# A change to a kernel

A Trainium2 kernel in raw Bass. Each change is traced through the code before it is run; then its result is given, and at the end why.

## The inputs

From the reference program:

~~~python
kernel_name = 'mk_gps_d2_gnn_r8_6b84e8'
~~~

The reference program's inputs, by name, type and shape:

~~~text
x: float32 [1250, 768]
src: int32 [20000]
dst: int32 [20000]
L0_gnn_W: float32 [64, 64]
L0_gnn_attn_l: float32 [1, 12, 64]
L0_gnn_attn_r: float32 [1, 12, 64]
L0_gnn_W_res: float32 [64, 64]
L0_mix_w_qkv: float32 [768, 2304]
L0_mix_w_proj: float32 [768, 768]
L0_mix_b_proj: float32 [768]
L0_ffn_router_w: float32 [8, 768]
L0_ffn_router_b: float32 [8]
L0_ffn_expert_w: float32 [8, 768, 768]
L0_ffn_expert_b: float32 [8, 768]
L1_gnn_W1: float32 [768, 768]
L1_gnn_b1: float32 [768]
L1_gnn_W2: float32 [768, 768]
L1_gnn_b2: float32 [768]
L1_mix_w_qkv: float32 [768, 2304]
L1_mix_w_proj: float32 [768, 768]
L1_mix_b_proj: float32 [768]
L1_ffn_Wg: float32 [8, 768]
L1_ffn_bg: float32 [8]
L1_ffn_W1: float32 [8, 768, 384]
L1_ffn_b1: float32 [8, 384]
L1_ffn_W2: float32 [8, 384, 768]
L1_ffn_b2: float32 [8, 768]
~~~

## The kernel

This version passes the check below. Parts that the changes do not touch are left out, as marked.

~~~python
import concourse.bass as bass
from concourse import mybir
F32 = mybir.dt.float32
FR = mybir.dt.float32r
BF16 = mybir.dt.bfloat16
F16 = mybir.dt.float16
I32 = mybir.dt.int32
U32 = mybir.dt.uint32
ALU = mybir.AluOpType
ACT = mybir.ActivationFunctionType
AX = mybir.AxisListType
P = 128
N = 1250
NT, T = 10, 125
C = 768
KC = C // P
E = 20000
ET = E // T
H, D = 12, 64
NP = H // 2
DW = D + 1
AR = 44
RCH = [(0, 313), (313, 313), (626, 312), (938, 312)]
NE = 8
FH = 384
KT = NT * 2
ET_MAX = (2 * N + NE * (P - 1)) // P
ET_MAX += ET_MAX % 2
ETC = ET_MAX + 2
CH = [(0, 418), (418, 416), (834, 416)]
XNB = 3
LN_AT = {L: L * NT for L in range(4)}
PA = 112
XGROUPS = [(0, 2), (2, 6), (6, 10)]
HC = C // 2
LN_EPS = 1e-5
SLOPE = 0.2
TINY = 1e-37
LOWEST = -3e38
ROUND_P = float(3 << 29)
SLOTS = 4
WSLOTS = 4
RSLOTS = 3
DCH = [(0, 4), (4, 4), (8, 2)]
UNITS = [(c, p) for c in range(len(DCH)) for p in range(NP)]
LATE = DCH[-1][0]
LN1_IN = {(c + 1) * NP + 1 + i: DCH[c][0] + i for c in range(len(DCH) - 1) for i in range(DCH[c][1])}
LG_AT = 384
DMAX = 4 * T
QC = [(o, 250) for o in range(0, N, 250)]
YB = {1: 4, 3: 7}
class Jobs:
    def __init__(self):
        self.owner, self.at = [], {}
    def add(self, name, owners):
        self.at[name] = len(self.owner)
        self.owner += owners
    def filled(self, m):
        return sum(o is not None for o in self.owner[:m + 1])
    def emptied(self, who, m):
        return sum(o == who for o in self.owner[:m + 1])
# ... lines 62 to 118 left out
def graph_transformer(nc, xn_d, y_d, x, src, dst, gW, gWT, gWresT, attnT, w0, wp0, bp0, rwT, rb, ewT, eb,
                      W1, b1c, W2, b2, w1, wp1, bp1, fgT, fbg, fW1, fb1, fW2, fb2, out):
    J = plan_jobs()
    cursor = [(nc.sbuf_base + 63) // 32 * 32]
    def sb(name, shape, dt=F32):
        n = 1
        for s in shape[1:]:
            n *= s
        n *= 2 if dt in (BF16, F16) else 4
        t = nc.alloc_sbuf_tensor_at(name, shape, dt, offset=cursor[0])
        cursor[0] += (n + 31) // 32 * 32
        return t[:]
    PS = nc.alloc_psum_tensor("PS", [P, 8, 512], F32)[:]
    X = sb("X", [T, NT, C])
    xt_base = cursor[0]
    XT = sb("XT", [P, KC, N])
    at_base = cursor[0]
    AT = sb("AT", [T, NT, N], FR)
# ... lines 137 to 145 left out
    U = sb("U", [T, NT, H])
# ... lines 147 to 151 left out
    io128 = sb("io128", [T, P], BF16)
    before = sb("before", [T, T], BF16)
# ... lines 154 to 156 left out
    IDXA = sb("IDXA", [T, KT], U32)
    GW = sb("GW", [T, 2, NT])
    RWS = sb("RWS", [P, 2, KC, NE])
    RBI = sb("RBI", [T, 2, NE])
    LG = sb("LG", [T, NT, NE])
    DT = sb("DT", [T, NT])
    base = cursor[0]
    top = nc.sbuf_usable_end // 32 * 32
    cursor[0] = top - XNB * C * 4
    XN = sb("XN", [T, XNB, C])
    cursor[0] = top - XNB * C * 4
    ARW = sb("ARW", [AR, N])
    cursor[0] = top - XNB * C * 4
    pref_i = sb("pref_i", [T, NE], I32)
    pcol_i = sb("pcol_i", [P, 1], I32)
    k128_i = sb("k128_i", [T, 32], I32)
    tq_i = sb("tq_i", [T, NT], I32)
    io128_i = sb("io128_i", [T, P], I32)
    cursor[0] = top - XNB * C * 4 - 8192
    EI = sb("EI", [80, 4, T], I32)
    EF = sb("EF", [80, 4, T])
    ES = sb("ES", [T, 2, ET])
    wide = sb("wide", [D, P])
    attn_sb = sb("attn_sb", [D, 2 * H])
    vv = sb("vv", [P, 2 * H])
    vz = sb("vz", [P, KC, AR])
    sel44 = sb("sel44", [H, P])
    gmax = sb("gmax", [H, 5])
    gcol = sb("gcol", [AR, 1])
    assert cursor[0] <= top - XNB * C * 4
    cursor[0] = base
    WS = sb("WS", [P, 2, KC * C])
    small = cursor[0]
    VR = sb("VR", [T, NT, NP, 2, D + 1])
    KVB = sb("KVB", [P, NP, P + 2])
    TK = sb("TK", [T, 2, HC])
    assert cursor[0] <= top - XNB * C * 4 - 8192, cursor[0]
    cursor[0] = small
    QT = sb("QT", [P, KC, N])
    cursor[0] = at_base
    KR = sb("KR", [T, NT, C])
    TQ = sb("TQ", [P, 2, 2, 418])
    BB = sb("BB", [T, C])
    LO = sb("LO", [T, 3, C])
    LD = sb("LD", [T, 2, 2 * 3 * 2])
    assert cursor[0] <= at_base + NT * N * 4
    cursor[0] = base
    RBS1 = sb("RB_1", [T, 2, DMAX])
    cursor[0] = base
    iota_i = sb("iota_i", [P, N], I32)
    iota = sb("iota", [P, N], F16)
    OHS = sb("OHS", [T, SLOTS, N], BF16)
    OHD = sb("OHD", [T, SLOTS, T], BF16)
    zeros = sb("zeros", [T, 512], BF16)
    AROW = sb("AROW", [T, 2, N])
    rb_base = cursor[0]
    RBS = [sb("RB_0", [T, 2, DMAX])]
    F = sb("F", [T, NT, H, DW])
    UT = sb("UT", [P, 2, 2, DMAX])
    assert cursor[0] <= top - XNB * C * 4 - 8192 - 4096, cursor[0]
    cursor[0] = top - XNB * C * 4 - 8192 - 3904
    WBD = sb("WBD", [P, 2 * P])
    gidx = sb("gidx", [80, 2, NT])
    gidx_i = sb("gidx_i", [80, 2, NT], I32)
    tidx = sb("tidx", [80, 2])
    tidx_i = sb("tidx_i", [80, 2], I32)
    mnx = sb("mnx", [80, 2, 2])
    hit = sb("hit", [80, 2, 2, NT])
    rng = sb("rng", [2 * NT, 1])
    span = sb("span", [1, 8, NT])
    table = sb("table", [1, 3, NT], I32)
    turns = sb("turns", [1, NT, ET // SLOTS])
    assert cursor[0] <= top - XNB * C * 4 - 8192
    cursor[0] = base + 5024
    WR = sb("WR", [T, WSLOTS, 2, DMAX])
    RBS += [RBS1, sb("RB_2", [T, 2, DMAX])]
    N1 = sb("N1", [T, 4, P])
    RDN = sb("RDN", [T, 4, 2])
    assert cursor[0] <= rb_base, (cursor[0], rb_base)
    cursor[0] = small
    RS = sb("RS", [T, 10, NT, NE])
    R1 = sb("R1", [T, 8, NT])
    SEL = sb("SEL", [T, NE, NT], BF16)
    SUMS = sb("SUMS", [T, NE, NT], BF16)
    CG = sb("CG", [T, NE, NT])
    EB4 = sb("EB4", [T, 4, NE])
    POS = sb("POS", [T, NT, 2])
    TB = sb("TB", [T, 2, KT])
    TL = sb("TL", [T, KT])
    OHR = sb("OHR", [T, KT, P], BF16)
    OT = sb("OT", [T, KT, ETC])
    TV = sb("TV", [T, KT, 2, ETC], BF16)
    TOKF = sb("TOKF", [P, ETC])
    DROW = sb("DROW", [1, N])
    TOK = sb("TOK", [P, ETC])
    XE = sb("XE", [1, ETC, NE])
    XT1 = sb("XT1", [1, 4, ETC])
    TAB = sb("TAB", [1, 3, ETC], I32)
    IDXF = sb("IDXF", [P, 2])
    IDX = sb("IDX", [P, 2], U32)
    EBB1 = sb("EBB1", [P, NE, C])
    assert cursor[0] <= top - XNB * C * 4
    cursor[0] = xt_base
    XG = sb("XG", [P, 2, C])
    XGT = sb("XGT", [P, 2, KC, P])
    YS = sb("YS", [P, 2, C])
    assert cursor[0] <= at_base
    cursor[0] = at_base
    BH = sb("BH", [P, NE, FH])
    HR = sb("HR", [P, 2, FH])
    HT = sb("HT", [P, FH // P, P])
    EBB3 = sb("EBB3", [P, NE, C])
    assert cursor[0] <= at_base + NT * N * 4
    cursor[0] = small
    QK = sb("QK", [P, KC, N])
    K2 = sb("K2", [P, 2, 418])
    JK = sb("JK", [P, 2, 418])
# ... lines 274 to 276 left out
    cursor[0] = yg_base
    BB1 = sb("BB1", [T, 2, C])
    assert cursor[0] <= top - XNB * C * 4
    cursor[0] = top - XNB * C * 4 - YB[3] * C * 4
    YG3 = sb("YG3", [T, YB[3], C])
    assert cursor[0] <= top - XNB * C * 4
    YG = {1: YG1, 3: YG3}
    cursor[0] = gt_base
    SQQ = sb("SQQ", [P, 2, KC, len(QC)])
    SQK = sb("SQK", [P, 2, KC, 3])
    S4 = sb("S4", [P, 4, KC])
    SC = sb("SC", [P, 6, KC])
    assert cursor[0] <= gt_base + NT * 2 * H * 4
    EBB = {1: EBB1, 3: EBB3}
    cursor[0] = base + KC * C * 4
    HH = sb("HH", [T, 2, NT, C], FR)
    hf_base = cursor[0]
    assert hf_base >= yg_base + 2 * C * 4
    HF = sb("HF", [T, 2, HC])
    TA = sb("TA", [P, 2, 418])
    B1C = sb("B1C", [P, KC])
    assert cursor[0] <= top - 5024, cursor[0]
    cursor[0] = hf_base
    DG = sb("DG", [T, NT, T])
    assert cursor[0] <= top - XNB * C * 4
    cursor[0] = top - 5024
    DB = sb("DB", [P, N])
# ... lines 304 to 308 left out
    pe_filled, act_emptied, dve_emptied = sem("pe_filled"), sem("act_emptied"), sem("dve_emptied")
    ln_var, ln_std, xn_ready = sem("ln_var"), sem("ln_std"), sem("xn_ready")
    wide_ready, edge_f, ranged, table_ready = sem("wide_ready"), sem("edge_f"), sem("ranged"), sem("table_ready")
    oh_ready, oh_free, acc_done, arow_ready, tr_filled, tr_emptied = (sem(s) for s in (
        "oh_ready", "oh_free", "acc_done", "arow_ready", "tr_filled", "tr_emptied"))
    vz_ready, gmax_ready, arw_ready, r_exp, r_out, f_ready = (sem(s) for s in (
        "vz_ready", "gmax_ready", "arw_ready", "r_exp", "r_out", "f_ready"))
    wbd_ready, wbd_zero, iota_done = sem("wbd_ready"), sem("wbd_zero"), sem("iota_done")
# ... lines 317 to 345 left out
    def bank(m):
        return PS[:, m % 8, :]
    def xn_stores(L, b):
        return 32 * (len(range(b, NT, XNB)) * (1 if L == 1 else 2))
    def summed(L, q):
        if L == 1:
            return q + 1
        return min(q + 2, KT) if q % 2 else max(q, 1)
    block_ctx = nc.Block()
    block = block_ctx.__enter__()
    R_ROWS = -(-H * N // C)
    TRR = []
# ... lines 358 to 368 left out
    def arrived(u):
        return 16 * sum(copies[v] for v in range(u + 1) if slot_of[v] == slot_of[u])
# ... lines 371 to 375 left out
    def _(sp):
        def x_group(g):
            t0, t1 = XGROUPS[g]
            xs = x[t0 * T:t1 * T, :].rearrange("(t p) c -> p t c", p=T)
            sp.dma_start(X[0:PA, t0:t1, :], xs[0:PA]).then_inc(x_in[g], 16)
            sp.dma_start(X[PA:T, t0:t1, :], xs[PA:T]).then_inc(x_in[g], 16)
        def load(u):
            kind, e = units[u]
# ... lines 384 to 396 left out
        def unit_left(u):
            sp.wait_ge(pe_filled, J.filled(used[u]))
        def expert_loads(L, u0, u1):
            sp.wait_ge(tab_ready, 1 if L == 1 else 2)
            for e in range(2, NE + (1 if L == 1 else 0)):
                first = nc.sync.value_load(TAB[0:1, 1, e - 1:e], min_val=0, max_val=ET_MAX)
                sp.wait_ge(y_filled[L], first + 1)
                load(u0 + e)
        x_group(0)
# ... lines 406 to 429 left out
        for u, (c, p) in enumerate(UNITS):
# ... lines 431 to 435 left out
            sp.dma_start(RBS[u % RSLOTS][:, :, 0:nt * T],
                         rows_d[2 * p:2 * p + 2, t0 * T:(t0 + nt) * T].partition_broadcast(T)).then_inc(rb_in[u % RSLOTS], 16)
        sp.wait_ge(fin_dve, len(UNITS))
        load(U_EW)
# ... lines 440 to 467 left out
    def _(pool):
        nc.gpsimd.memset(ident, 0.0).then_inc(pool_step, 1)
        pool.wait_ge(pool_step, 1)
        nc.gpsimd.affine_select(out=ident, in_=ident, compare_op=ALU.not_equal, fill=1.0, base=0,
                                pattern=[[-1, P]], channel_multiplier=1).then_inc(consts, 1)
        nc.gpsimd.iota(pref_i, pattern=[[-1, NE]], base=NE, channel_multiplier=0).then_inc(consts, 1)
        nc.gpsimd.iota(pcol_i, pattern=[[1, 1]], base=0, channel_multiplier=1).then_inc(consts, 1)
        nc.gpsimd.iota(k128_i, pattern=[[P, 32]], base=0, channel_multiplier=0).then_inc(consts, 1)
        nc.gpsimd.iota(tq_i, pattern=[[1, NT]], base=0, channel_multiplier=0).then_inc(consts, 1)
        nc.gpsimd.iota(io128_i, pattern=[[1, P]], base=0, channel_multiplier=0).then_inc(consts, 1)
        nc.gpsimd.iota(gidx_i, pattern=[[T, 2], [T, NT]], base=0, channel_multiplier=0).then_inc(consts, 1)
        nc.gpsimd.iota(tidx_i, pattern=[[80, 2]], base=0, channel_multiplier=1).then_inc(consts, 1)
        pool.wait_ge(pe_filled, J.filled(J.at[f"proj0_{NT - 1}"] + 1))
        nc.gpsimd.iota(iota_i, pattern=[[1, N]], base=0, channel_multiplier=0).then_inc(consts, 1)
        pool.wait_ge(w_ready, 2 * NT * len(UNITS))
        for t in range(NT):
            d = AT[:, t, t * T:(t + 1) * T]
            nc.gpsimd.tensor_tensor(d, d.bitcast(F32), ident[0:T, 0:T], ALU.add).then_inc(loops, 1)
        def gather(L, n, b):
            tok = TOK[:, bass.ds(n, 1)]
            nc.gpsimd.tensor_tensor(IDXF[:, b:b + 1], tok, ones[:, 0:1], ALU.mult)
            pool.drain()
            nc.gpsimd.tensor_copy(IDX[:, b:b + 1], IDXF[:, b:b + 1])
            pool.drain()
            fetch(L, b)
        def fetch(L, b):
            nc.gpsimd.indirect_dma_start(out=XG[:, b, :], out_offset=None, in_=xn_d,
                                         in_offset=bass.IndirectOffsetOnAxis(ap=IDX[:, b:b + 1], axis=0)
                                         ).then_inc(xg_in[L][b], 16)
# ... lines 497 to 522 left out
    def _(pe):
        def begin(m):
            for k in range(m - 8, -1, -1):
                if k % 8 == m % 8 and J.owner[k]:
                    pe.wait_ge(act_emptied if J.owner[k] == "act" else dve_emptied, J.emptied(J.owner[k], k))
                    break
            return bank(m)
        def transpose_tile(L, t, m):
            pe.wait_ge(xn_ready, L * NT + t + 1)
            for b in range(2):
                ps = begin(m + b)
                for k in range(3):
                    last = nc.tensor.transpose(ps[:, k * T:(k + 1) * T],
                                               XN[:, t % XNB, (3 * b + k) * P:(3 * b + k + 1) * P], ident[0:T, 0:T])
                last.then_inc(pe_filled, 1)
        def weights(u):
            pe.wait_ge(w_in[slot_of[u]], arrived(u))
            return W3[slot_of[u]]
        def rows(m0, lhsT, w, t, halves=2, last_inc=None):
            for b in range(halves):
                ps = begin(m0 + b)
                for k in range(KC):
                    last = nc.tensor.matmul(ps[0:T, 0:HC], lhsT[:, k, t * T:(t + 1) * T], w[:, k, b * HC:(b + 1) * HC],
                                            start=(k == 0), stop=(k == KC - 1))
                last.then_inc(pe_filled, 1)
        def columns(m0, w, rhs):
            for q in range(KC):
                for c, (o, n) in enumerate(CH):
                    ps = begin(m0 + 3 * q + c)
                    for k in range(KC):
                        last = nc.tensor.matmul(ps[:, 0:n], w[:, k, q * P:(q + 1) * P], rhs[:, k, o:o + n],
                                                start=(k == 0), stop=(k == KC - 1))
                    last.then_inc(pe_filled, 1)
        pe.wait_ge(consts, 1)
        transpose_tile(0, 0, J.at["lnt0_0"])
        for t in range(NT):
# ... lines 559 to 577 left out
            if t == 2:
# ... lines 579 to 582 left out
                ps = begin(J.at["attn_vec"])
                nc.tensor.matmul(ps[:, 0:2 * H], wide, attn_sb, start=True, stop=True).then_inc(pe_filled, 1)
        pe.wait_ge(vz_ready, 1)
        for b in range(2):
# ... lines 587 to 592 left out
            last.then_inc(pe_filled, 1)
        pe.wait_ge(dve_emptied, J.emptied("dve", J.at["kvsum"] - 1))
        pe.wait_ge(act_emptied, J.emptied("act", J.at["kvsum"] - 1))
        for p in range(NP):
# ... lines 597 to 604 left out
        ps = begin(J.at["att_max"])
        nc.tensor.matmul(ps[:, 0:1], sel44, gmax[:, 4:5], start=True, stop=True).then_inc(pe_filled, 1)
        w = weights(2)
        for q in range(KC):
# ... lines 609 to 614 left out
            if q == 1:
# ... lines 616 to 619 left out
                last.then_inc(pe_filled, 1)
        pe.wait_ge(dve_emptied, J.emptied("dve", J.at[f"q0_{KC - 1}"] + 2))
        def linear(t):
            for b in range(2):
                ps = begin(J.at[f"lin{t}"] + b)
                for p in range(3):
                    last = nc.tensor.matmul(ps[0:T, p * (P + 2):(p + 1) * (P + 2)], QT[:, 3 * b + p, t * T:(t + 1) * T],
                                            KVB[:, 3 * b + p, :], start=True, stop=True)
                last.then_inc(pe_filled, 1)
        def turned_rows(t):
            for b in range(2):
                ps = begin(J.at[f"lint{t}"] + b)
                pe.wait_ge(lo_ready, 2 * t + b + 1)
                for k in range(3):
                    last = nc.tensor.transpose(ps[:, k * T:(k + 1) * T], LO[:, t % 3, (3 * b + k) * P:(3 * b + k + 1) * P],
                                               ident[0:T, 0:T])
                last.then_inc(pe_filled, 1)
        def projected(t):
            pe.wait_ge(act_emptied, J.emptied("act", J.at[f"lint{t}"] + 1))
            rows(J.at[f"proj0_{t}"], QT, w, t)
# ... lines 640 to 652 left out
        pe.wait_ge(act_emptied, J.emptied("act", m))
        pe.wait_ge(dve_emptied, J.emptied("dve", m))
        pe.wait_ge(wbd_ready, 64)
        def turn_round(r):
            kind, g, q = TRR[r]
            if r >= 2:
                pe.wait_ge(tr_emptied, r - 1)
            ps = PS[0:T, 6 + r % 2, :]
            if kind == "ft":
                for k in range(3):
                    last = nc.tensor.matmul(ps[:, k * P:(k + 1) * P], XT[:, 3 * q + k, g * T:(g + 1) * T], WBD[:, 0:P],
                                            start=True, stop=True)
            else:
                if q == 0:
                    pe.wait_ge(arow_ready, 3 * (g + 1))
                for k in range(4 * q, min(4 * q + 4, NT)):
                    last = nc.tensor.transpose(ps[:, (k % 4) * T:(k % 4 + 1) * T], AROW[:, g % 2, k * T:(k + 1) * T],
                                               ident[0:T, 0:T])
            last.then_inc(tr_filled, 1)
        round_of = {key: r for r, key in enumerate(TRR)}
        for g in range(NT):
            n = nc.tensor.value_load(table[0:1, 1, g:g + 1], min_val=1, max_val=ET // SLOTS)
            done_before = nc.tensor.value_load(table[0:1, 2, g:g + 1], min_val=0, max_val=ET * NT // SLOTS)
            if g >= 2:
                pe.wait_ge(arow_ready, 3 * (g - 1))
            for c, (o, w) in enumerate(CH):
                nc.tensor.matmul(PS[0:T, 3 * (g % 2) + c, 0:w], zeros[:, 0:T], zeros[:, 0:w], start=True, stop=True)
            for q in range(2):
                turn_round(round_of["ft", g, q])
            with nc.tensor.Fori(0, n) as j:
                u = done_before + j
                for k in range(SLOTS):
                    pe.wait_ge(oh_ready, u * (2 * SLOTS) + 2 * k + 2)
                    for c, (o, w) in enumerate(CH):
                        last = nc.tensor.matmul(PS[0:T, 3 * (g % 2) + c, 0:w], OHD[:, k, :], OHS[:, k, o:o + w],
                                                start=False, stop=True, skip_group_check=True)
                    last.then_inc(oh_free, 1)
            nc.tensor.matmul(PS[0:T, 3 * (g % 2) + 2, 0:16], zeros[:, 0:T], zeros[:, 0:16], start=False, stop=True,
                             skip_group_check=True).then_inc(acc_done, 1)
            if g >= 1:
                for q in range(3):
                    turn_round(round_of["at", g - 1, q])
        for q in range(3):
            turn_round(round_of["at", NT - 1, q])
        pe.wait_ge(tr_emptied, len(TRR))
        pe.wait_ge(f_ready, 1)
        def turned_unit(u):
            c, p = UNITS[u]
            t0, nt = DCH[c]
            if u:
                pe.wait_ge(fin_dve, u)
            for i in range(nt):
                t = t0 + i
# ... lines 706 to 713 left out
        def turned_half(t, b):
            if b == 0:
                pe.wait_ge(xn_ready, LN_AT[1] + t + 1)
                if 0 < t < LATE:
                    pe.wait_ge(lg_emptied, t)
            elif t < LATE:
                pe.wait_ge(tn_emptied, 2 * t + 1)
            ps = PS[:, 7 if t < LATE else 2 * (t - LATE) + b, :]
            for k in range(3):
                last = nc.tensor.transpose(ps[:, k * T:(k + 1) * T],
                                           XN[:, t % XNB, (3 * b + k) * P:(3 * b + k + 1) * P], ident[0:T, 0:T])
            last.then_inc(tn_filled, 1)
        def logits(n, ps, t):
            for k in range(KC):
                last = nc.tensor.matmul(ps, XT[:, k, t * T:(t + 1) * T], RWS[:, n, k, :], start=(k == 0), stop=(k == KC - 1))
            return last
        def logits1(t):
            pe.wait_ge(tn_emptied, 2 * t + 2)
            if t:
                pe.wait_ge(lg_emptied, t)
            logits(0, PS[0:T, 7, LG_AT + t * NE:LG_AT + (t + 1) * NE], t).then_inc(lg_filled, 1)
        for u, (c, p) in enumerate(UNITS):
            n = DCH[c][1] * T
# ... lines 737 to 771 left out
        def route(L):
# ... lines 773 to 777 left out
            nc.tensor.matmul(ps[0:T, 0:n], onesb, SUMS.rearrange("p e t -> p (e t)"), start=False, stop=True)
            nc.tensor.matmul(ps[0:T, n:n + NE], onesb, SUMS[:, :, NT - 1], start=True, stop=True).then_inc(pe_filled, 1)
            ps = begin(J.at[f"tokens{L}"])
            pe.wait_ge(tv_ready, k)
# ... lines 782 to 787 left out
            pe.wait_ge(act_emptied, J.emptied("act", m))
            pe.wait_ge(dve_emptied, J.emptied("dve", m))
        def turn(L, n, a, wait_in):
            pe.wait_ge(xg_in[L][a], wait_in)
# ... lines 792 to 802 left out
        def weights_of(L, n, u0):
            e = nc.tensor.value_load(TAB[0:1, 0, bass.ds(n, 1)], min_val=0, max_val=NE - 1)
            c = copies[u0]
            pe.wait_ge(w_in[0], (e // 2) * (16 * c) + arrived(u0))
            pe.wait_ge(w_in[1], ((e + 1) // 2) * (16 * c) + (arrived(u0 + 1) - 16 * c))
            return e % 2
# ... lines 809 to 811 left out
        def expert0(n, a):
            slot = weights_of(1, n, U_EW)
            pe.wait_ge(xgt_ready[1], n + 2)
            pe.wait_ge(y_free[1], n + 1)
            for b in range(2):
                for k in range(KC):
                    last = nc.tensor.matmul(PS[:, 4 + 2 * a + b, 0:HC], XGT[:, a, k, :],
                                            WS[:, bass.ds(slot, 1), k * C + b * HC:k * C + (b + 1) * HC].rearrange("p a b -> p (a b)"),
                                            start=(k == 0), stop=(k == KC - 1))
            last.then_inc(y_filled[1], 1)
# ... lines 822 to 837 left out
        ps = begin(J.at["deg_cols"])
# ... lines 839 to 864 left out
        w = weights(U_MIX1 + 3)
        pe.wait_ge(dve_emptied, J.emptied("dve", J.at["v1"] + 17))
        for t in range(NT):
            rows(J.at["proj1"] + 2 * t, QK, w, t)
# ... lines 869 to 905 left out
        FC = FH // P
        def hidden(n, a):
            slot = weights_of(3, n, U_FF)
            pe.wait_ge(xgt_ready[3], n + 2)
            if not isinstance(n, int):
                pe.wait_ge(hid_summed[3], n)
            for k in range(KC):
                last = nc.tensor.matmul(PS[:, 2 + a, 0:FH], XGT[:, a, k, :],
                                        WS[:, bass.ds(slot, 1), k * FH:(k + 1) * FH].rearrange("p a b -> p (a b)"),
                                        start=(k == 0), stop=(k == KC - 1))
            last.then_inc(hid_filled[3], 1)
        def turn_hidden(n, a):
            pe.wait_ge(hid_ready[3], n + 1)
            pe.wait_ge(ht_ready[3], n + 1)
            for k in range(FC):
                last = nc.tensor.transpose(PS[:, 4, k * P:(k + 1) * P], HR[:, a, k * P:(k + 1) * P], ident)
            last.then_inc(ht_filled[3], 1)
        def expert1(n, a):
            e = nc.tensor.value_load(TAB[0:1, 0, bass.ds(n, 1)], min_val=0, max_val=NE - 1)
            slot = e % 2
            pe.wait_ge(ht_ready[3], n + 2)
            pe.wait_ge(y_free[3], n + 1)
            for b in range(2):
                for k in range(FC):
                    o = KC * FH + k * C + b * HC
                    last = nc.tensor.matmul(PS[:, 5 + b, 0:HC], HT[:, k, :],
                                            WS[:, bass.ds(slot, 1), o:o + HC].rearrange("p a b -> p (a b)"),
                                            start=(k == 0), stop=(k == FC - 1))
            last.then_inc(y_filled[3], 1)
# ... lines 935 to 947 left out
    def _(act):
        def full(m):
            act.wait_ge(pe_filled, J.filled(m))
            return bank(m)
        def root(L, t):
            act.wait_ge(ln_var, LN_AT[L] + t + 1)
            nc.scalar.activation(std[:, t:t + 1], std[:, t:t + 1], ACT.Sqrt).then_inc(ln_std, 1)
        def turned_tile(L, t):
            for b in range(2):
                ps = full(J.at[f"lnt{L}_{t}"] + b)
                nc.scalar.activation(XT[:, 3 * b:3 * b + 3, t * T:(t + 1) * T],
                                     ps[:, 0:3 * T].rearrange("p (k n) -> p k n", k=3), ACT.Copy).then_inc(act_emptied, 1)
        def lower_exp(tmp, ps, m_sem):
            nc.scalar.activation(tmp, ps, ACT.Relu, scale=-1.0)
            nc.scalar.drain()
            nc.scalar.activation(tmp, tmp, ACT.Exp, scale=-1.0).then_inc(m_sem, 1)
# ... lines 964 to 1018 left out
        round_of = {key: r for r, key in enumerate(TRR)}
# ... lines 1020 to 1034 left out
        def keep_rows(L, t):
            b = t % XNB
            act.wait_ge(xn_ready, L * NT + t + 1)
            act.dma_start(xn_d[t * T:t * T + PA, :], XN[0:PA, b, :]).then_inc(xn_out[b], 16)
            act.dma_start(xn_d[t * T + PA:(t + 1) * T, :], XN[PA:T, b, :]).then_inc(xn_out[b], 16)
        def empty_half(t, b):
            act.wait_ge(tn_filled, 2 * t + b + 1)
            ps = PS[:, 7 if t < LATE else 2 * (t - LATE) + b, :]
            nc.scalar.activation(XT[:, 3 * b:3 * b + 3, t * T:(t + 1) * T],
                                 ps[:, 0:3 * T].rearrange("p (k n) -> p k n", k=3), ACT.Copy).then_inc(tn_emptied, 1)
# ... lines 1045 to 1072 left out
        def route(k):
            act.wait_ge(gexp_in, k)
            nc.scalar.activation(RS[:, 1], RS[:, 0], ACT.Exp).then_inc(gexp_out, 1)
            act.wait_ge(gates_ready, k)
            nc.scalar.activation(TV[:, :, 1, :], OT, ACT.Copy, scale=pcol[0:T, :]).then_inc(tv_ready, 1)
        def columns_of(L, n, a):
            act.wait_ge(turned_n[L], n + 2)
            b0 = 2 * a if L == 1 else 0
            if not isinstance(n, int):
                act.wait_ge(y_filled[L] if L == 1 else hid_filled[L], n)
            for b in range(2):
                nc.scalar.activation(XGT[:, a, 3 * b:3 * b + 3, :], PS[:, b0 + b, 0:3 * P].rearrange("p (k n) -> p k n", k=3),
                                     ACT.Copy)
            nc.scalar.drain().then_inc(xgt_ready[L], 1)
        def store(L, n, a):
            act.wait_ge(y_free[L], n + (3 if L == 1 else 2))
            act.dma_start(y_d[bass.ds(n * P, P), :], YS[:, a, :]).then_inc(ys_out[L][a], 16)
# ... lines 1090 to 1103 left out
        def q1_column(c, q):
            o, n = QC[c]
            ps = full(J.at[f"q1a_{c}"] + q if q < 3 else J.at[f"q1b_{c}"] + q - 3)
            nc.scalar.activation(QK[:, q, o:o + n], ps[:, 0:n], ACT.Copy, accum_out=SQQ[:, 0, q, c:c + 1])
            nc.scalar.activation(JK[:, q % 2, 0:n], ps[:, 0:n], ACT.Square, accum_out=SQQ[:, 1, q, c:c + 1])
            nc.scalar.drain().then_inc(act_emptied, 1)
# ... lines 1110 to 1113 left out
        ps = full(J.at["deg_cols"])
# ... lines 1115 to 1141 left out
        def scaled_rows(name, k):
            for r in range(20):
                t, b = r // 2, r % 2
                ps = full(J.at[name] + r)
                if 20 * k + r >= 2:
                    act.wait_ge(hf_used, 20 * k + r - 1)
                nc.scalar.activation(HF[:, b, :], ps[0:T, 0:HC], ACT.Copy, scale=DT[:, t:t + 1]).then_inc(act_emptied, 1)
                nc.scalar.drain()
                nc.scalar.activation(HH[:, 0, t, b * HC:(b + 1) * HC], HF[:, b, :], ACT.Copy).then_inc(hf_hi, 1)
        scaled_rows("conv1", 0)
        act.wait_ge(misc_in, 16)
        for r in range(18):
            q, c = r // 3, r % 3
            o, n = CH[c]
            act.wait_ge(dve_emptied, J.emptied("dve", J.at["agg1"] + r))
            nc.scalar.activation(XT[:, q, o:o + n], TA[:, r % 2, 0:n], ACT.Relu, bias=B1C[:, q:q + 1]).then_inc(h1_ready, 1)
        scaled_rows("conv2", 1)
# ... lines 1159 to 1173 left out
        def gelu(n, a):
            act.wait_ge(hid_summed[3], n + 2)
            nc.scalar.activation(HR[:, a, :], HR[:, a, :], ACT.Gelu).then_inc(hid_ready[3], 1)
        def hidden_columns(n):
            act.wait_ge(ht_filled[3], n + 2)
            act.wait_ge(y_filled[3], n + 1)
            nc.scalar.activation(HT, PS[:, 4, 0:FH].rearrange("p (k n) -> p k n", k=FH // P), ACT.Copy).then_inc(ht_ready[3], 1)
        columns_of(3, 0, 0)
        columns_of(3, 1, 1)
# ... lines 1183 to 1191 left out
    def _(dve):
        def full(m):
            dve.wait_ge(pe_filled, J.filled(m))
            return bank(m)
        V = nc.vector
# ... lines 1197 to 1223 left out
        def half_stats(t, b):
            V.bn_stats(stats[:, t, 6 * b:6 * b + 6], X[:, t, b * HC:(b + 1) * HC])
        def spread_of(L, t):
            for b in range(2):
                half_stats(t, b)
            V.drain()
            V.bn_aggr(mv[:, t, :], stats[:, t, :])
            V.drain()
            V.tensor_scalar(std[:, t:t + 1], mv[:, t, 1:2], LN_EPS, None, ALU.add).then_inc(ln_var, 1)
        def normal(L, t):
            dve.wait_ge(ln_std, LN_AT[L] + t + 1)
            V.reciprocal(rstd[:, t:t + 1], std[:, t:t + 1])
            V.drain()
            if t >= XNB:
                if L == 1:
                    dve.wait_ge(tn_filled, 2 * (t - XNB) + 2)
                else:
                    dve.wait_ge(pe_filled, J.filled(J.at[f"lnt{L}_{t - XNB}"] + 1))
                if L in (1, 3):
                    b = t % XNB
                    dve.wait_ge(xn_out[b], xn_stores(L, b) - xn_stores(1, b) + 32 * (t // XNB))
            V.tensor_scalar(XN[:, t % XNB, :], X[:, t, :], mv[:, t, 0:1], rstd[:, t:t + 1], ALU.subtract,
                            ALU.mult).then_inc(xn_ready, 1)
        def x_arrived(t):
            for g, (t0, t1) in enumerate(XGROUPS):
                if t == t0:
                    dve.wait_ge(x_in[g], 32)
        for t in range(2):
            x_arrived(t)
            spread_of(0, t)
            normal(0, t)
        for t in range(NT):
            if t + 2 < NT:
                x_arrived(t + 2)
                spread_of(0, t + 2)
                normal(0, t + 2)
            if t == 0:
                dve.wait_ge(e_in, 32)
                V.tensor_copy(EF, EI).then_inc(edge_f, 1)
            if t == 1:
                ps = full(J.at["edges"])
                V.tensor_copy(ES.rearrange("p a b -> p (a b)"), ps[0:T, 0:320]).then_inc(dve_emptied, 1)
                for a in range(2):
                    V.tensor_reduce(mnx[:, 0, a:a + 1], EF[:, 2 + a, :], AX.X, ALU.min)
                    V.tensor_reduce(mnx[:, 1, a:a + 1], EF[:, 2 + a, :], AX.X, ALU.max)
                V.drain()
                for a in range(2):
                    V.tensor_scalar(hit[:, a, 0, :], gidx[:, 0, :], mnx[:, 1, a:a + 1], None, ALU.is_le)
                V.drain()
                for a in range(2):
                    V.scalar_tensor_tensor(out=hit[:, a, 1, :], in0=gidx[:, 1, :], scalar=mnx[:, 0, a:a + 1],
                                           in1=hit[:, a, 0, :], op0=ALU.is_gt, op1=ALU.mult)
                V.drain()
                V.tensor_scalar(mnx[:, 0, :], tidx, -1.0, float(ET), ALU.mult, ALU.add)
                V.tensor_scalar(mnx[:, 1, :], tidx, 1.0, None, ALU.add)
                V.drain()
                for a in range(2):
                    V.tensor_scalar(hit[:, a, 0, :], hit[:, a, 1, :], mnx[:, 0, a:a + 1], None, ALU.mult)
                V.drain()
                for a in range(2):
                    V.tensor_scalar(hit[:, a, 1, :], hit[:, a, 1, :], mnx[:, 1, a:a + 1], None, ALU.mult)
                V.drain().then_inc(ranged, 1)
            if t == 2:
                ps = full(J.at["spans"])
                V.tensor_reduce(rng, ps[0:2 * NT, 0:160], AX.X, ALU.max)
                V.drain().then_inc(ranged, 1)
                V.drain().then_inc(dve_emptied, 1)
            if t == 3:
                ps = full(J.at["rng"])
                V.tensor_copy(span[:, 0:2, :].rearrange("p a b -> p (a b)"), ps[0:1, 0:2 * NT]).then_inc(dve_emptied, 1)
                V.drain()
                V.tensor_tensor(span[:, 3, :], span[:, 0, :], span[:, 1, :], ALU.add)
                V.tensor_scalar(span[:, 2, :], span[:, 0, :], -1.0, float(ET), ALU.mult, ALU.add)
                V.drain()
                V.tensor_scalar(span[:, 3, :], span[:, 3, :], float(-ET), 1.0, ALU.add, ALU.max)
                V.drain()
                V.tensor_scalar(span[:, 7, :], span[:, 3, :], 1.0 / SLOTS, None, ALU.mult)
                V.drain()
                V.tensor_tensor(turns, span[:, 7, :].unsqueeze(2).to_broadcast([1, NT, ET // SLOTS]),
                                io128[0:1, 0:ET // SLOTS].unsqueeze(1).to_broadcast([1, NT, ET // SLOTS]), ALU.is_gt)
                V.drain()
                V.tensor_reduce(span[:, 3, :], turns, AX.X, ALU.add)
                V.drain()
                V.tensor_scalar(span[:, 6, :], span[:, 3, :], float(-SLOTS), float(ET), ALU.mult, ALU.add)
                V.memset(span[:, 5, :], 0.0)
                V.drain()
                V.tensor_tensor(span[:, 2, :], span[:, 2, :], span[:, 6, :], ALU.min)
                V.tensor_tensor_scan(out=span[:, 4, :], data0=span[:, 3, :], data1=span[:, 5, :], initial=0.0, op0=ALU.add, op1=ALU.add)
                V.drain()
                V.tensor_tensor(span[:, 4, :], span[:, 4, :], span[:, 3, :], ALU.subtract)
                V.drain()
                V.tensor_copy(table, span[:, 2:5, :])
                V.drain().then_inc(table_ready, 1)
                ps = full(J.at["attn_vec"])
                V.tensor_copy(vv, ps[:, 0:2 * H]).then_inc(dve_emptied, 1)
                V.drain()
                vzf = vz.rearrange("p a b -> p (a b)")
                step = AR + 2
                for side in range(2):
# ... lines 1323 to 1327 left out
            for b in range(2):
# ... lines 1329 to 1331 left out
                V.scalar_tensor_tensor(out=KR[:, t, b * HC:(b + 1) * HC], in0=ps[0:T, 0:HC], scalar=0.0,
                                       in1=TK[:, n % 2, :], op0=ALU.max, op1=ALU.add).then_inc(dve_emptied, 1)
        for b in range(2):
            ps = full(J.at["att_rows"] + b)
            for c in range(2):
                o, n = RCH[2 * b + c]
                V.tensor_reduce(gmax[:, 2 * b + c:2 * b + c + 1], ps[c * D:c * D + H, 0:n], AX.X, ALU.max)
                V.tensor_copy(ARW[:, o:o + n], ps[c * D:c * D + AR, 0:n])
            V.drain().then_inc(dve_emptied, 1)
        V.tensor_reduce(gmax[:, 4:5], gmax[:, 0:4], AX.X, ALU.max)
        V.drain().then_inc(gmax_ready, 1)
        for p in range(NP):
            ps = full(J.at["kvsum"] + p)
            for r in range(2):
                rr = slice(r * D, (r + 1) * D)
                V.tensor_copy(KVB[rr, p, r * D:(r + 1) * D], ps[rr, 0:D])
                V.tensor_copy(KVB[rr, p, P + r:P + r + 1], ps[rr, D:D + 1])
            V.drain().then_inc(dve_emptied, 1)
        ps = full(J.at["att_max"])
        V.tensor_copy(gcol, ps[0:AR, 0:1]).then_inc(dve_emptied, 1)
        V.drain()
        V.tensor_scalar(ARW[0:H, :], ARW[0:H, :], gcol[0:H, :], None, ALU.subtract)
        V.tensor_scalar(ARW[32:32 + H, :], ARW[32:32 + H, :], gcol[32:32 + H, :], 0.0, ALU.add, ALU.max)
        V.drain().then_inc(arw_ready, 1)
        for r in range(18):
# ... lines 1357 to 1362 left out
            V.scalar_tensor_tensor(out=QT[:, r // 3, o:o + n], in0=ps[:, 0:n], scalar=0.0, in1=TQ[:, r % 4 // 2, r % 2, 0:n],
                                   op0=ALU.max, op1=ALU.add).then_inc(dve_emptied, 1)
        V.drain()
        def normal_rows(t):
            for b in range(2):
                ps = full(J.at[f"lin{t}"] + b)[0:T, 0:3 * (P + 2)].rearrange("p (k n) -> p k n", k=3)
                ld = LD[:, t % 2, 6 * b:6 * b + 6].rearrange("p (k r) -> p k r", k=3)
                V.reciprocal(ld, ps[:, :, P:])
                V.drain()
                if b == 0 and t >= 3:
                    dve.wait_ge(pe_filled, J.filled(J.at[f"lint{t - 3}"] + 1))
                V.tensor_tensor(LO[:, t % 3, b * HC:(b + 1) * HC].rearrange("p (k r d) -> p k r d", k=3, r=2),
                                ps[:, :, 0:P].rearrange("p k (r d) -> p k r d", r=2),
                                ld.unsqueeze(3).to_broadcast([T, 3, 2, D]), ALU.mult).then_inc(lo_ready, 1)
                V.drain().then_inc(dve_emptied, 1)
        def add_tile(name, t):
            for b in range(2):
                ps = full(J.at[name] + b)
                xs = X[:, t, b * HC:(b + 1) * HC]
                V.tensor_tensor(xs, ps[0:T, 0:HC], xs, ALU.add).then_inc(dve_emptied, 1)
        def add_rows(name, n=20):
            for r in range(n):
                t, b = r // 2, r % 2
                ps = full(J.at[name] + r)
                xs = X[:, t, b * HC:(b + 1) * HC]
                V.tensor_tensor(xs, ps[0:T, 0:HC], xs, ALU.add).then_inc(dve_emptied, 1)
        V.drain()
        normal_rows(0)
        normal_rows(1)
        for t in range(NT):
            if t + 2 < NT:
                normal_rows(t + 2)
            if t:
                add_tile(f"proj0_{t - 1}", t - 1)
        add_tile(f"proj0_{NT - 1}", NT - 1)
        V.drain()
        dve.wait_ge(consts, 9)
        V.memset(zeros, 0.0)
        V.tensor_copy(iota, iota_i)
        V.drain().then_inc(iota_done, 1)
        for g in range(NT):
            t0 = nc.vector.value_load(table[0:1, 0, g:g + 1], min_val=0, max_val=ET - SLOTS)
            n = nc.vector.value_load(table[0:1, 1, g:g + 1], min_val=1, max_val=ET // SLOTS)
            done_before = nc.vector.value_load(table[0:1, 2, g:g + 1], min_val=0, max_val=ET * NT // SLOTS)
            if g == 0:
                nc.vector.engine_nop().then_inc(oh_free, SLOTS)
            with nc.vector.Fori(0, n) as j:
                u = done_before + j
                tile = nc.s_assert_within(t0 + j * SLOTS, 0, ET - SLOTS, skip_runtime_bounds_check_because=
                                          "a span's first tile is at most ET less the tiles of its turns")
                for k in range(SLOTS):
                    dve.wait_ge(oh_free, u * SLOTS + k + 1)
                    V.tensor_scalar(OHD[:, k, :], iota[0:T, g * T:(g + 1) * T], ES[:, 1, bass.ds(tile + k, 1)],
                                    None, ALU.is_equal).then_inc(oh_ready, 1)
                    V.tensor_scalar(OHS[:, k, :], iota[0:T, :], ES[:, 0, bass.ds(tile + k, 1)],
                                    None, ALU.is_equal).then_inc(oh_ready, 1)
        dve.wait_ge(tr_emptied, len(TRR))
        def denominators(u):
            nt = DCH[UNITS[u][0]][1]
            dve.wait_ge(fin_pe, u + 1)
            rdn = RDN[:, 0:nt, :].rearrange("p t j -> p (t j)")
            V.tensor_scalar(rdn, PS[0:T, 5, 0:2 * nt], TINY, None, ALU.max)
            V.drain()
            V.reciprocal(rdn, rdn)
            V.drain().then_inc(rdn_ready, 1)
        def add_unit(u):
            c, p = UNITS[u]
            t0, nt = DCH[c]
            dve.wait_ge(n1_ready, u + 1)
            z = N1[:, 0:nt, :]
            V.tensor_tensor(z, z, PS[0:T, 6, 0:nt * P].rearrange("p (t c) -> p t c", t=nt), ALU.add)
            V.drain()
            xs = X[:, t0:t0 + nt, p * P:(p + 1) * P]
            V.scalar_tensor_tensor(out=xs, in0=z, scalar=0.0, in1=xs, op0=ALU.max, op1=ALU.add).then_inc(fin_dve, 1)
        dve.wait_ge(small_in, 64)
        def bias_logits(t):
            dve.wait_ge(lg_filled, t + 1)
            V.tensor_tensor(LG[:, t, :], PS[0:T, 7, LG_AT + t * NE:LG_AT + (t + 1) * NE], RBI[:, 0, :],
                            ALU.add).then_inc(lg_emptied, 1)
        for u, (c, p) in enumerate(UNITS):
            t0, nt = DCH[c]
            dve.wait_ge(rb_in[u % RSLOTS], 16 * (u // RSLOTS + 1))
            for s in range(NT):
# ... lines 1446 to 1452 left out
                for j in range(2):
                    h = 2 * p + j
                    V.scalar_tensor_tensor(out=WR[:, k % WSLOTS, j, 0:nt * T], in0=RBS[u % RSLOTS][:, j, 0:nt * T],
                                           scalar=U[:, s, h:h + 1], in1=AT[:, s, t0 * T:(t0 + nt) * T].bitcast(F32),
                                           op0=ALU.max, op1=ALU.mult).then_inc(w_ready, 1)
                if u in LN1_IN and s == 1:
                    V.drain()
# ... lines 1460 to 1480 left out
        for t in range(LATE, NT):
            V.tensor_scalar(std[:, t:t + 1], mv[:, t, 1:2], LN_EPS, None, ALU.add).then_inc(ln_var, 1)
        for t in range(LATE, NT):
            normal(1, t)
# ... lines 1485 to 1487 left out
        def route(L, k, normalised):
# ... lines 1489 to 1493 left out
            def step(ins):
                V.drain()
# ... lines 1496 to 1521 left out
            step(V.tensor_tensor(g(4), ps[0:T, 0:n].rearrange("p (e t) -> p t e", e=NE),
                                 EB4[:, 2, :].unsqueeze(1).to_broadcast([T, NT, NE]), ALU.add).then_inc(dve_emptied, 1))
            step(V.tensor_tensor(terms, picks, g(4).unsqueeze(1).to_broadcast([T, 2, NT, NE]), ALU.mult))
            step(V.tensor_reduce(POS.rearrange("p t k -> p k t"), terms, AX.X, ALU.add))
# ... lines 1526 to 1534 left out
            for q in range(KT):
                V.tensor_scalar(OHR[:, q, :], io128, TL[:, q:q + 1], None, ALU.is_equal).then_inc(ranked, 1)
            V.tensor_copy(IDXA, pos)
            ps = full(J.at[f"tokens{L}"])
            step(V.tensor_scalar(TOKF, ps[:, 0:ETC], float(T), None, ALU.mult))
            V.tensor_tensor(IDX, TOKF[:, 0:2], ps[:, ETC:ETC + 2], ALU.add)
            V.drain().then_inc(tok_ready, 1)
            V.tensor_tensor(TOK, TOKF, ps[:, ETC:2 * ETC], ALU.add).then_inc(dve_emptied, 1)
            one = lambda n: XT1[:, n, :]
            kk = k128[0:1, :]
# ... lines 1545 to 1565 left out
        def expert_rows(L, n, a, i):
            b0 = 4 + 2 * a if L == 1 else 5
            e = nc.vector.value_load(TAB[0:1, 0, bass.ds(n, 1)], min_val=0, max_val=NE - 1)
            dve.wait_ge(y_filled[L], n + 2)
            dve.wait_ge(ys_out[L][a], i * 16 + 16)
            V.tensor_tensor(YS[:, a, :].rearrange("p (b c) -> p b c", b=2), PS[:, b0:b0 + 2, 0:HC],
                            EBB[L][:, bass.ds(e, 1), :].rearrange("p a (b c) -> p (a b) c", b=2), ALU.add).then_inc(y_free[L], 1)
        def weighted(L, t, n):
            q = 2 * t + n
            dve.wait_ge(yg_in[L][q % YB[L]], 16 * (q // YB[L] + 1))
            V.scalar_tensor_tensor(out=X[:, t, :], in0=YG[L][:, q % YB[L], :], scalar=GW[:, n, t:t + 1], in1=X[:, t, :],
                                   op0=ALU.mult, op1=ALU.add).then_inc(yg_used[L], 1)
# ... lines 1578 to 1616 left out
        V.scalar_tensor_tensor(out=SC[:, 4], in0=SC[:, 2], scalar=float(N), in1=SC[:, 3], op0=ALU.mult, op1=ALU.add)
# ... lines 1618 to 1622 left out
        for r in range(18):
# ... lines 1624 to 1626 left out
            V.scalar_tensor_tensor(out=QK[:, q, o:o + n], in0=ps[:, 0:n], scalar=SC[:, 5, q:q + 1], in1=QK[:, q, o:o + n],
                                   op0=ALU.mult, op1=ALU.mult).then_inc(dve_emptied, 1)
        for q in range(3):
            ps = full(J.at["dinv"] + q)
# ... lines 1631 to 1639 left out
        def low_parts(k):
            for r in range(20):
                t, b = r // 2, r % 2
                dve.wait_ge(hf_hi, 20 * k + r + 1)
                V.tensor_tensor(HH[:, 1, t, b * HC:(b + 1) * HC], HF[:, b, :],
                                HH[:, 0, t, b * HC:(b + 1) * HC].bitcast(F32), ALU.subtract).then_inc(hf_used, 1)
# ... lines 1646 to 1673 left out
        def hidden_bias(n, a):
            dve.wait_ge(hid_filled[3], n + 2)
            if not isinstance(n, int):
                dve.wait_ge(ht_filled[3], n)
            e = nc.vector.value_load(TAB[0:1, 0, bass.ds(n, 1)], min_val=0, max_val=NE - 1)
            V.tensor_tensor(HR[:, a, :], PS[:, 2 + a, 0:FH], BH[:, bass.ds(e, 1), :].rearrange("p a b -> p (a b)"),
                            ALU.add).then_inc(hid_summed[3], 1)
# ... lines 1681 to 1694 left out
def kernel(x, src, dst, L0_gnn_W, L0_gnn_attn_l, L0_gnn_attn_r, L0_gnn_W_res, L0_mix_w_qkv, L0_mix_w_proj,
# ... lines 1696 to 1712 left out
    for name, a in given:
        a = _np.ascontiguousarray(a)
        arrays[f"in_{name}"] = a
        args[name] = nc.dram_tensor(f"in_{name}", a.shape, mybir.dt.from_np(a.dtype), kind="ExternalInput").ap()
    out = nc.dram_tensor("out_x", (N, C), F32, kind="ExternalOutput").ap()
    xn_d = nc.dram_tensor("xn_rows", (N, C), F32).ap()
    y_d = nc.dram_tensor("expert_rows", (ET_MAX * P, C), F32).ap()
# ... lines 1720 to 1723 left out
~~~

## The check

Each version is built for the chip and then run in the instruction-level simulator with its race detector on. The run must end, and the outputs must be finite and agree with the reference within bounds. A version can fail by a data race, a semaphore race, a deadlock, NaN or inf, wrong values, a read of memory that it has not written, or a refusal by the build. The simulator fills memory that was never written with NaN and refuses most reads of bytes that still belong to an earlier tile.

## Change 1, to the kernel above

~~~diff
--- before.py
+++ after.py
@@ -38,7 +38,9 @@
 TINY = 1e-37
 LOWEST = -3e38
 ROUND_P = float(3 << 29)
-SLOTS = 4
+SLOTS = 3
+TURNS = -(-ET // SLOTS)
+ETP = TURNS * SLOTS
 WSLOTS = 4
 RSLOTS = 3
 DCH = [(0, 4), (4, 4), (8, 2)]
@@ -175,7 +177,7 @@
     cursor[0] = top - XNB * C * 4 - 8192
     EI = sb("EI", [80, 4, T], I32)
     EF = sb("EF", [80, 4, T])
-    ES = sb("ES", [T, 2, ET])
+    ES = sb("ES", [T, 2, ETP])
     wide = sb("wide", [D, P])
     attn_sb = sb("attn_sb", [D, 2 * H])
     vv = sb("vv", [P, 2 * H])
@@ -209,7 +211,7 @@
     OHD = sb("OHD", [T, SLOTS, T], BF16)
     zeros = sb("zeros", [T, 512], BF16)
     AROW = sb("AROW", [T, 2, N])
-    rb_base = cursor[0]
+    cursor[0] = rb_base = base + 5024 + WSLOTS * 2 * DMAX * 4 + 2 * DMAX * 4 + 4 * P * 4 + 64
     RBS = [sb("RB_0", [T, 2, DMAX])]
     F = sb("F", [T, NT, H, DW])
     UT = sb("UT", [P, 2, 2, DMAX])
@@ -225,7 +227,7 @@
     rng = sb("rng", [2 * NT, 1])
     span = sb("span", [1, 8, NT])
     table = sb("table", [1, 3, NT], I32)
-    turns = sb("turns", [1, NT, ET // SLOTS])
+    turns = sb("turns", [1, NT, TURNS], BF16)
     assert cursor[0] <= top - XNB * C * 4 - 8192
     cursor[0] = base + 5024
     WR = sb("WR", [T, WSLOTS, 2, DMAX])
@@ -671,22 +673,22 @@
             last.then_inc(tr_filled, 1)
         round_of = {key: r for r, key in enumerate(TRR)}
         for g in range(NT):
-            n = nc.tensor.value_load(table[0:1, 1, g:g + 1], min_val=1, max_val=ET // SLOTS)
-            done_before = nc.tensor.value_load(table[0:1, 2, g:g + 1], min_val=0, max_val=ET * NT // SLOTS)
-            if g >= 2:
-                pe.wait_ge(arow_ready, 3 * (g - 1))
-            for c, (o, w) in enumerate(CH):
-                nc.tensor.matmul(PS[0:T, 3 * (g % 2) + c, 0:w], zeros[:, 0:T], zeros[:, 0:w], start=True, stop=True)
-            for q in range(2):
-                turn_round(round_of["ft", g, q])
-            with nc.tensor.Fori(0, n) as j:
-                u = done_before + j
+            n = nc.tensor.value_load(table[0:1, 1, g:g + 1], min_val=2, max_val=TURNS)
+            done_before = nc.tensor.value_load(table[0:1, 2, g:g + 1], min_val=0, max_val=TURNS * NT)
+            def counted(u, first):
                 for k in range(SLOTS):
                     pe.wait_ge(oh_ready, u * (2 * SLOTS) + 2 * k + 2)
                     for c, (o, w) in enumerate(CH):
                         last = nc.tensor.matmul(PS[0:T, 3 * (g % 2) + c, 0:w], OHD[:, k, :], OHS[:, k, o:o + w],
-                                                start=False, stop=True, skip_group_check=True)
+                                                start=(first and k == 0), stop=True, skip_group_check=True)
                     last.then_inc(oh_free, 1)
+            for q in range(2):
+                turn_round(round_of["ft", g, q])
+            if g >= 2:
+                pe.wait_ge(arow_ready, 3 * (g - 1))
+            counted(done_before, True)
+            with nc.tensor.Fori(1, n) as j:
+                counted(done_before + j, False)
             nc.tensor.matmul(PS[0:T, 3 * (g % 2) + 2, 0:16], zeros[:, 0:T], zeros[:, 0:16], start=False, stop=True,
                              skip_group_check=True).then_inc(acc_done, 1)
             if g >= 1:
@@ -1262,7 +1264,8 @@
                 V.tensor_copy(EF, EI).then_inc(edge_f, 1)
             if t == 1:
                 ps = full(J.at["edges"])
-                V.tensor_copy(ES.rearrange("p a b -> p (a b)"), ps[0:T, 0:320]).then_inc(dve_emptied, 1)
+                V.memset(ES[:, :, ET:], -1.0)
+                V.tensor_copy(ES[:, :, 0:ET], ps[0:T, 0:2 * ET].rearrange("p (a b) -> p a b", a=2)).then_inc(dve_emptied, 1)
                 for a in range(2):
                     V.tensor_reduce(mnx[:, 0, a:a + 1], EF[:, 2 + a, :], AX.X, ALU.min)
                     V.tensor_reduce(mnx[:, 1, a:a + 1], EF[:, 2 + a, :], AX.X, ALU.max)
@@ -1295,16 +1298,16 @@
                 V.tensor_tensor(span[:, 3, :], span[:, 0, :], span[:, 1, :], ALU.add)
                 V.tensor_scalar(span[:, 2, :], span[:, 0, :], -1.0, float(ET), ALU.mult, ALU.add)
                 V.drain()
-                V.tensor_scalar(span[:, 3, :], span[:, 3, :], float(-ET), 1.0, ALU.add, ALU.max)
+                V.tensor_scalar(span[:, 3, :], span[:, 3, :], float(-ET), float(SLOTS + 1), ALU.add, ALU.max)
                 V.drain()
-                V.tensor_scalar(span[:, 7, :], span[:, 3, :], 1.0 / SLOTS, None, ALU.mult)
+                V.tensor_scalar(span[:, 7, :], span[:, 3, :], 1.0 / SLOTS, -1.0 / 1024, ALU.mult, ALU.add)
                 V.drain()
-                V.tensor_tensor(turns, span[:, 7, :].unsqueeze(2).to_broadcast([1, NT, ET // SLOTS]),
-                                io128[0:1, 0:ET // SLOTS].unsqueeze(1).to_broadcast([1, NT, ET // SLOTS]), ALU.is_gt)
+                V.tensor_tensor(turns, span[:, 7, :].unsqueeze(2).to_broadcast([1, NT, TURNS]),
+                                io128[0:1, 0:TURNS].unsqueeze(1).to_broadcast([1, NT, TURNS]), ALU.is_gt)
                 V.drain()
                 V.tensor_reduce(span[:, 3, :], turns, AX.X, ALU.add)
                 V.drain()
-                V.tensor_scalar(span[:, 6, :], span[:, 3, :], float(-SLOTS), float(ET), ALU.mult, ALU.add)
+                V.tensor_scalar(span[:, 6, :], span[:, 3, :], float(-SLOTS), float(ETP), ALU.mult, ALU.add)
                 V.memset(span[:, 5, :], 0.0)
                 V.drain()
                 V.tensor_tensor(span[:, 2, :], span[:, 2, :], span[:, 6, :], ALU.min)
@@ -1401,15 +1404,15 @@
         V.tensor_copy(iota, iota_i)
         V.drain().then_inc(iota_done, 1)
         for g in range(NT):
-            t0 = nc.vector.value_load(table[0:1, 0, g:g + 1], min_val=0, max_val=ET - SLOTS)
-            n = nc.vector.value_load(table[0:1, 1, g:g + 1], min_val=1, max_val=ET // SLOTS)
-            done_before = nc.vector.value_load(table[0:1, 2, g:g + 1], min_val=0, max_val=ET * NT // SLOTS)
+            t0 = nc.vector.value_load(table[0:1, 0, g:g + 1], min_val=0, max_val=ETP - SLOTS)
+            n = nc.vector.value_load(table[0:1, 1, g:g + 1], min_val=2, max_val=TURNS)
+            done_before = nc.vector.value_load(table[0:1, 2, g:g + 1], min_val=0, max_val=TURNS * NT)
             if g == 0:
                 nc.vector.engine_nop().then_inc(oh_free, SLOTS)
             with nc.vector.Fori(0, n) as j:
                 u = done_before + j
-                tile = nc.s_assert_within(t0 + j * SLOTS, 0, ET - SLOTS, skip_runtime_bounds_check_because=
-                                          "a span's first tile is at most ET less the tiles of its turns")
+                tile = nc.s_assert_within(t0 + j * SLOTS, 0, ETP - SLOTS, skip_runtime_bounds_check_because=
+                                          "a span's first tile is at most ETP less the tiles of its turns")
                 for k in range(SLOTS):
                     dve.wait_ge(oh_free, u * SLOTS + k + 1)
                     V.tensor_scalar(OHD[:, k, :], iota[0:T, g * T:(g + 1) * T], ES[:, 1, bass.ds(tile + k, 1)],
~~~

### Trace

1. The diff, in order.
- Constants: SLOTS 4→3, TURNS = ceil(160/3) = 54, ETP = 162.
- ES widens to [T, 2, 162].
- rb_base becomes a formula, and OHS and OHD shrink with SLOTS.
- turns becomes [1, 10, 54] in BF16.
- PE: the zeroing matmuls on banks 3*(g%2)+c go. A peeled first turn uses `start=True`, and `Fori(1, n)` follows. The `arow_ready` wait moves behind the two "ft" rounds.
- DVE: the ES tail gets a memset of -1. The turn count, the clamp on a span's first tile and the load bounds change.

2. Low layout from `base`. iota_i takes 5024, iota 2528, OHS 7500→7520, OHD 750→768, zeros 1024 and AROW 10000→10016, so AROW ends at base+26880. The formula gives rb_base = 5024+16000+4000+2048+64 = base+27136, above AROW and a multiple of 32. The other view holds WR at 5024..21024, RB_2 to 25024, N1 to 27072 and RDN to 27104. `assert cursor[0] <= rb_base` holds by 32 bytes. RB_1 ends at 4000, short of WR.

3. Do the moved buffers meet live data? AROW was at 19616..29632 and is now at 16864..26880. WR meets only AROW slot 0, as before, and DVE writes WR after `dve.wait_ge(tr_emptied, len(TRR))`, when every transpose of AROW has ended. RB_2 (21024..25024) met both AROW slots before (the slot border was at 24616) and meets both now (border at 21864). Its load wait is in omitted lines; the set of slots it must cover is unchanged, slot 1's last use at g=9 included. RB_0 at 27136..31136 is above AROW, and its old bytes were also in WS slot 1. AROW now touches WS slot 0 (up to 18432), last read for a projection. AROW is filled only after acc_done, which PE raises behind all projections. F moves down to 31136..62336 and UT ends at 70336; both stay in PE-read weights or QT, and F is made from "ft" rounds issued after proj0.

4. Upper blocks. With ES at 1296→1312, the 8192 block is 2016+2016+1312+512+96+96+1056+512+32+32 = 7680, which fits. The 3904 block is 1024+96+96+32+32+32+160+32+320+128+1088 = 3040, which fits. turns holds 0 or 1, exact in BF16; the reduce output is the F32 span row.

5. ES contents. `V.memset(ES[:, :, ET:], -1.0)` writes columns 160 and 161 of both rows, and the copy writes 0..159. The bytes are disjoint, so the pair needs no drain between them. Later drains on DVE precede the one-hot loop. A pad tile compares -1 with iota ≥ 0: both one-hots are zero. `ps[0:T, 0:2*ET]` is the old 320 columns.

6. Turn count. The length is max(L, 4), span7 = L/3 - 1/1024, and turns counts i in 0..53 below it.
- L=4: 1.332 gives 2.
- L=6: 1.999 gives 2.
- L=7: 2.332 gives 3.
- L=159: 52.999 gives 53.
- L=160: 53.332 gives 54.
Fp32 rounding of 1/3 is far below 1/1024, so this is ceil(L/3). `io128[0:1, 0:TURNS]` needs 54 of 128 columns. An empty span has L=-160 and is raised to 4, giving n=2. Thus min_val=2 and max_val=54 are true bounds.

7. Tile range. span6 = 162-3n, and the first tile is min(first, 162-3n). For n=2 the start is at most 156 and the last tile read is at most 161. For n=54 the start is 0 and the last tile is 161. A start pulled back still reaches 161, so no edge of the span is lost. Extra tiles hold other destinations, which OHD masks to zero. `s_assert_within(..., 0, ETP - SLOTS)` allows 159, and the last turn starts at 159 at most.

8. Handshake. DVE gives oh_free 3 at g=0. For u=0 it waits 1, 2, 3; PE's wait for k=0 is oh_ready ≥ 2, the second increment of slot 0. For u=1, k=0, DVE waits oh_free ≥ 4, which is PE's release of slot 0. A middle turn u=20, k=1: PE waits 124 = 20*6+4, and DVE has made exactly 124 increments once that slot is written. At the last turn, k=2, PE waits 6u+6. PE executes 1+(n-1) turns against DVE's n, and done_before is the same exclusive sum on both. The largest total is 540 turns, giving oh_ready 3240 against 3200 before. With n ≥ 2, `Fori(1, n)` always has a trip.

9. Does a bank start properly? At k=0 of the first turn, three matmuls with `start=True` cover widths 418, 416 and 416 over 125 partitions, the area of the removed zeroing. The Trainium skill's PSUM page says first_mm clears the bank's bits over the written quadrants and overwrites; the later `start=False` matmuls then add. `first and k == 0` is true once per bank and g. The tail dummy adds zeros to 16 columns and carries acc_done; MATMULs complete in program order, as the TensorE page states, so it is last.

10. Could the peeled turn overwrite banks still being read, or the moved wait cause a cycle? For g ≥ 2, `pe.wait_ge(arow_ready, 3 * (g - 1))` stands directly before counted(..., True), so the banks of g-2 are emptied. The "ft" rounds ahead of it use banks 6 and 7, guarded by tr_emptied. In iteration g-1, the "at" round for g-2 already waited for the same 3*(g-1), so at its new place the wait adds nothing. For g=0 and 1 the waits on act_emptied and dve_emptied through m remain.

11. zeros was read at g=0 before any one-hot. Its first read is now the dummy after oh_ready waits, and DVE's drain after `V.memset(zeros, 0.0)` precedes those increments. The reader is thus better ordered than before. OHD and OHS stay BF16 operands in SBUF.

12. No fault follows from the printed lines. The riskiest new access is the `start=True` write of the peeled turn into banks 3*(g%2)+c, closed by the arow_ready wait in front of it; next comes the read of padded ES columns 160 and 161, closed by the memset. Some risk stays in the omitted load waits (RB_2 over the moved AROW) and in a loop starting at 1. The forecast is a pass.

Verdict before the run: it passes the check (chance of passing: 88 in 100).

### Result

The version passed the check. It also gave the right result on a Trainium2 chip.

## Why change 1 passed

A near version failed with a data race:

~~~text
RaceCondition: Single-core race (core 0)
WRITE(TK_97) without proper synchronization with prior op WRITE(WBD_114) that updates wbd_ready to 16, but this WRITE only waited on wbd_ready >= 0. The prior op is SDMA packets on HWDGE queue of SP (qSPDynamicHW) engines 0,1,2,3,4,5,6,7,8,9,10,11,12,13,14,15 (#13 on engine 0).
Prior Instruction I-190 :  SP DMACopy wait:S[wbd_zero]>=1 out=[dt.float32@WBD_114_set:[[256, 64], [1, 64]]] in=[dt.float32@in_gWT_set:[[64, 64], [1, 64]]] queue=qSPDynamicHW mode=Copy oob_is_err=True cce_op=AluOpType.bypass single_packet=False ant_dge_precooked=False  update:S[wbd_ready]+=16
[cut]
~~~

From that version to this one:

~~~diff
--- before.py
+++ after.py
@@ -216,6 +216,6 @@
     F = sb("F", [T, NT, H, DW])
     UT = sb("UT", [P, 2, 2, DMAX])
-    assert cursor[0] <= top - XNB * C * 4 - 8192 - 4736, cursor[0]
-    cursor[0] = top - XNB * C * 4 - 8192 - 4736
+    assert cursor[0] <= top - XNB * C * 4 - 8192 - 4096, cursor[0]
+    cursor[0] = top - XNB * C * 4 - 8192 - 3904
     WBD = sb("WBD", [P, 2 * P])
     gidx = sb("gidx", [80, 2, NT])
@@ -228,5 +228,5 @@
     span = sb("span", [1, 8, NT])
     table = sb("table", [1, 3, NT], I32)
-    turns = sb("turns", [1, NT, TURNS])
+    turns = sb("turns", [1, NT, TURNS], BF16)
     assert cursor[0] <= top - XNB * C * 4 - 8192
     cursor[0] = base + 5024
~~~

The tight place is the scratch block that starts with WBD. In another view TK lies below it, and no assert compares TK's end with WBD's start; TK's assert only reaches `top - XNB * C * 4 - 8192`.

With 54 turns in F32, `turns` takes 2160 bytes (2176 padded) and the block totals 4128, more than 3904. The near version therefore started the block at `- 4736`, 832 bytes lower. The message shows the cost: a WRITE of TK_97 races with I-190, the SP DMA that writes WBD_114 from in_gWT. The TK write waited only on wbd_ready >= 0. That WBD now reaches into TK's bytes follows from the message and those two lines; the exact overlap depends on `base`, which left-out lines fix.

`turns = sb("turns", [1, NT, TURNS], BF16)` takes 1080 bytes (1088 padded), so the block is 3040 and the start stays at `- 3904`, where the earlier kernel, with 1600 bytes of F32 turns and 3552 in all, also had it. Only 0 and 1 are stored, exact in BF16, and the sum goes to F32 span. The deciding rule comes from the message: an engine's write to bytes that an earlier SP DMA writes needs an ordering wait. The near version was not run on a chip as far as is shown.

The trace in hindsight. The forecast was right. Step 4 decided the risk the near version met, by its 3040 sum against 3904, but it never compared WBD with TK, and step 12 ranked other places first. Step 3 is false in "both stay in PE-read weights or QT": QT's data ends at base+66864, while UT runs from 62336 to 70336, over the ends of VR (to 68064) and into KVB (68064 to 71184). The other sums recount correctly. Step 3 on the RB_2 load and step 10 on banks at g=0 and 1 rested on left-out lines; the run settles both for the simulator, along with the loop from 1.

To carry over. When a grown scratch buffer shares memory by hand-set offsets, compare the block's start with every buffer of the other views below it, as well as its end with the assert. Here a narrower exact dtype kept the start in place, while lowering it let a DMA write collide with TK.
